# A change to a kernel

A Trainium2 kernel in raw Bass. Each change is traced through the code before it is run; then its result is given, and at the end why.

## The inputs

From the reference program:

~~~python
kernel_name = 'mk_decoder_postln_d2_seqx_r8_7ba2c5'
~~~

The reference program's inputs, by name, type and shape:

~~~text
x: float32 [4, 256, 128]
ctx_512: float32 [4, 1601, 64]
L0_attn_Wq: float32 [128, 128]
L0_attn_bq: float32 [128]
L0_attn_Wk: float32 [128, 128]
L0_attn_bk: float32 [128]
L0_attn_Wv: float32 [128, 128]
L0_attn_bv: float32 [128]
L0_attn_Wo: float32 [128, 128]
L0_attn_bo: float32 [128]
L0_xattn_Wk: float32 [128, 128]
L0_xattn_bk: float32 [128]
L0_xattn_Wq: float32 [128, 128]
L0_xattn_bq: float32 [128]
L0_xattn_Wv: float32 [128, 128]
L0_xattn_bv: float32 [128]
L0_xattn_Wck: float32 [64, 128]
L0_xattn_bck: float32 [128]
L0_xattn_Wcq: float32 [128, 128]
L0_xattn_bcq: float32 [128]
L0_xattn_Wcv: float32 [64, 128]
L0_xattn_bcv: float32 [128]
L0_xattn_Wp: float32 [128, 128]
L0_xattn_bp: float32 [128]
L0_ffn_Wg: float32 [8, 128]
L0_ffn_W1: float32 [8, 256, 128]
L0_ffn_b1: float32 [8, 256]
L0_ffn_W2: float32 [8, 256, 128]
L0_ffn_b2: float32 [8, 256]
L0_ffn_W3: float32 [8, 128, 256]
L0_ffn_b3: float32 [8, 128]
L1_attn_w_in: float32 [128, 256]
L1_attn_b_in: float32 [256]
L1_attn_w_gx: float32 [8, 32, 16]
L1_attn_b_gx: float32 [128]
L1_attn_w_ga: float32 [8, 32, 16]
L1_attn_b_ga: float32 [128]
L1_attn_a_real_param: float32 [128]
L1_attn_a_imag_param: float32 [128]
L1_attn_w_out: float32 [256, 128]
L1_attn_b_out: float32 [128]
L1_xattn_Wq: float32 [128, 128]
L1_xattn_bq: float32 [128]
L1_xattn_Wk: float32 [64, 128]
L1_xattn_bk: float32 [128]
L1_xattn_Wv: float32 [64, 128]
L1_xattn_bv: float32 [128]
L1_ffn_w1_w: float32 [512, 128]
L1_ffn_w1_s: float32 [512]
L1_ffn_w2_w: float32 [512, 128]
L1_ffn_w2_s: float32 [512]
L1_ffn_h1_w: float32 [512, 512]
L1_ffn_h1_s: float32 [512]
L1_ffn_h2_w: float32 [512, 512]
L1_ffn_h2_s: float32 [512]
L1_ffn_w3_w: float32 [128, 512]
L1_ffn_w3_s: float32 [128]
~~~

## The kernel

This version passes the check below. Parts that the changes do not touch are left out, as marked.

~~~python
from contextlib import ExitStack
import numpy as np
import concourse.bass as bass
from concourse import mybir
ALU = mybir.AluOpType
ACT = mybir.ActivationFunctionType
AX = mybir.AxisListType
F32 = mybir.dt.float32
BF16 = mybir.dt.bfloat16
F32R = mybir.dt.float32r
U32 = mybir.dt.uint32
NB, TQ, C = 4, 256, 128
T = NB * TQ
H, HD = 16, 8
TK, CC = 1601, 64
# ... lines 16 to 20 left out
ROWS = 6 * HD
KROWS = ROWS + 2
GROUP = 64
VW = HD + 1
E, DFF = 8, 256
HID = 512
CH = 512
NCH = T // CH
# ... lines 29 to 32 left out
PART_AT = (1, 2, 0)
KPART = (0, 0, 0, 1, 1, 2)
# ... lines 35 to 41 left out
EXP_LN = "natural_log_exp_and_others"
# ... lines 43 to 45 left out
def columns_of(tensor, widths):
    at, views = 0, []
# ... lines 48 to 51 left out
def decoder_program(nc, a, out):
    persistent = ExitStack()
    with persistent:
        def keep(name, shape, dt=F32):
            return persistent.enter_context(nc.sbuf_tensor(name, shape, dt))
# ... lines 57 to 59 left out
        def sems(stack, *names):
            made = [sem_owner[0].enter_context(nc.semaphore(n)) for n in names]
            if sem_owner[0] is first_sems:
                first_named.extend(made)
            return made
        X = keep("X", [C, T])
        R = keep("R", [C, T])
        base = keep("base", [128, a["base"].shape[1]])
        mean_out, averager, ident, biases = columns_of(base, [C, C, 128, len(BIAS_COLUMNS)])
        ctx_t = keep("ctx_t", [128, NB, TK])
        col = {n: biases[:, i:i + 1] for i, n in enumerate(BIAS_COLUMNS)}
        kc_scr = nc.dram_tensor("kc_scr", [NB, 64, 6, 2, TK], BF16).ap()
        xs_scr = {n: nc.dram_tensor(f"{n}_scr", [NB, 64, 6, 2, TQ], BF16).ap() for n in ("ks", "qs", "qc")}
        exp_scr = nc.dram_tensor("exp_scr", [E, 2, 128, 3 * DFF], F32).ap()
# ... lines 74 to 106 stand in the diff
            parts = pe, pe2, act, act2, dve, x_ready
            return (*parts, act_log, act_exp) if apart else parts
        b3 = keep("b3", [E, C])
        later = {n: keep(f"w_{n}", a[n].shape) for n in ("wg", "iota")}
        slots_scope = ExitStack()
        persistent.enter_context(slots_scope)
        def slot(name, shape, dt):
            return slots_scope.enter_context(nc.sbuf_tensor(name, shape, dt))
# ... lines 115 to 121 left out
        def held(scope, name, shape, dt=F32):
            return scope.enter_context(nc.sbuf_tensor(name, shape, dt))
        later.update({n: held(outputs_scope, f"w_{n}", a[n].shape) for n in ("spread", "wp", "wp_all")})
        later["ident"] = ident
        DEN = 4 * 2 * TQ // 128
# ... lines 127 to 139 left out
        with ExitStack() as st:
# ... lines 141 to 156 left out
            s1 = ps[:, 4:8, :].rearrange("p (n e) k -> p n e k", e=2)
# ... lines 158 to 234 left out
            pe_ln, pe_ln2, act_ln, act_ln2, dve_ln, x_ready = ln_parts(st, "ln1", by_chunk[:, :, 0], by_chunk[:, :, 1], g_r,
                                                                       buffers=(qsq, *ln1_buffers))
# ... lines 237 to 255 left out
            with nc.Block() as block:
                @block.sync
                def _(sp):
# ... lines 259 to 264 left out
                    def split_out(kind, b):
# ... lines 266 to 268 left out
                        for part, ready in enumerate(((j_hi, j + 1), (j_mid, j + 1), lows(j))):
                            sp.wait_ge(*ready)
                            for r in range(6):
                                if rows[r] == part:
                                    src = xk[:, part, q] if kind == "ks" else xq[:, PART_AT[part], ("qc", "qs").index(kind), q]
# ... lines 274 to 281 left out
                    def load_split(kind, m):
# ... lines 283 to 285 left out
                        for e in range(2):
                            row = 16 * g + HD * e
                            dst = ks[s][head_rows(e)] if kind == "ks" else qq[s][head_rows(e), ("qc", "qs").index(kind)]
                            src = xs_scr[kind][b, row:row + HD].rearrange("c r j t -> (c r) (j t)")
                            sp.dma_start(dst, src).then_inc(slot_in[s] if kind == "qc" else self_in[s], 16)
                    def max_rows(m):
                        s = m % SLOTS
                        sp.wait_ge(mrow_ready, m + 1)
                        for e in range(2):
                            for part in range(2):
                                at = GROUP * e + ROWS + part
                                sp.dma_start(qq[s][at:at + 1, :, :, :].rearrange("o k j (t q) -> o (k j t) q", t=2),
                                             mrow[s][8 * e:8 * e + 8, part, :]).then_inc(max_in[s], 16)
                    for c in range(NCH):
                        at = slice(c * CH, (c + 1) * CH)
# ... lines 301 to 339 left out
                def _(pool):
# ... lines 341 to 350 left out
                    def parts_out(b):
# ... lines 352 to 355 left out
                        for r in range(6):
                            src = (hi, mid, low)[KPART[r]]
# ... lines 358 to 386 left out
                    def split_slab(i):
# ... lines 388 to 390 left out
                        whole = min(w, TK - c0)
# ... lines 392 to 976 left out
        def right(name, shape, dt=F32):
# ... lines 978 to 981 left out
        up_in, down_in = ([persistent.enter_context(nc.semaphore(f"{n}_in{s}")) for s in range(2)] for n in ("up", "down"))
# ... lines 983 to 985 left out
def emit_rest(nc, a, out, keep, sems, first_sems, first_named, ln_parts, X, R, ctx_t, col, scopes, later, experts, b3,
# ... lines 987 to 989 left out
    def load_up(sp, e, s):
        for part in range(2):
            src = parts_of_all[part, bass.ds(e, 1), :, 0:2 * DFF].rearrange("o p n -> (o p) n")
            sp.dma_start(up_w[s][part][:].bitcast(F32), src).then_inc(up_in[s], 16)
        sp.dma_start(exp_bias[s][:], a["wexp"][bass.ds(e, 1), :, 3 * DFF:].rearrange("o p n -> (o p) n")).then_inc(up_in[s], 16)
    def load_down(sp, e, s):
        for part in range(2):
            src = parts_of_all[part, bass.ds(e, 1), :, 2 * DFF:].rearrange("o p n -> (o p) n")
# ... lines 998 to 1002 left out
    NM = HID // 128
# ... lines 1004 to 1006 left out
    with ExitStack() as st:
        def sb(name, shape, dt=F32):
            return st.enter_context(nc.sbuf_tensor(name, shape, dt))
# ... lines 1010 to 1013 left out
        w12 = sb("w12", [128, 8, 4])
# ... lines 1015 to 1019 left out
        NF = DFF // 128
        comb_bc = [sb(f"comb_bc{s}", [128, T]) for s in range(2)]
        sg = sb("sg", [128, 2, CH])
        hv = sb("hv", [128, 2, CH])
        whole = sb("whole4", [128, 4, CH])
        hh = [sb(f"hh_{part}", [128, 4, CH], F32R) for part in ("high", "low")]
        xa = [sb(f"x4_{part}", [C, T], F32R) for part in ("high", "low")]
        ln_buffers = [sb(f"ln_{n}", [C, T]) for n in ("sq", "ln", "rstd")]
        ps = st.enter_context(nc.psum_tensor("ps4", [128, 8, 512], F32))
        (r_kept, gates, chain, expd, combs, comb_ps, comb_sb, first_ps, stored) = sems(
            st, "r_kept", "gates", "b3_chain", "expd", "combs", "comb_ps", "comb_sb", "first_ps", "stored")
        comb_in = sems(st, "comb_in0", "comb_in1")
        (x_high, x_low, full_done, high_done, later_in, gv_ready, sg_done, hv_done, h_done, w3_done, out_done, r_ready) = sems(
            st, "b4_x_high", "b4_x_low", "b4_full", "b4_high", "b4_later", "gv_ready", "sg_done", "hv_done", "h_done", "w3_done", "moe_out", "b4_r")
        pe_ln2_c, pe_ln2_v, act_ln2_c, act_ln2_v, dve_ln2, x2_ready = ln_parts(
            st, "ln2", ps[:, 4:6, :], ps[:, 6:8, :], r_kept, buffers=ln_buffers, first=1)
        pe_ln, pe_ln2, act_ln, act_ln2, dve_ln, x_ready = ln_parts(
# ... lines 1037 to 1039 left out
        tiles = [(f, c) for f in range(NF) for c in range(NCH)]
        NT = len(tiles)
        with nc.Block() as block:
# ... lines 1043 to 1074 left out
            def _(pe):
# ... lines 1076 to 1099 left out
                def passes(o, weight, x, start):
                    pe.matmul(o, weight[0], x[0], start=start, stop=False, skip_group_check=True)
                    pe.matmul(o, weight[0], x[1], start=False, stop=False, skip_group_check=True)
                    return pe.matmul(o, weight[1], x[0], start=False, stop=True, skip_group_check=True)
                def up(i, s, k):
                    f, c = tiles[k]
                    done = i * (2 * NT) + (s * NT + k + 1)
                    pe.wait_ge(sg_done, done)
                    pe.wait_ge(hv_done, done)
                    for m in range(2):
                        at = m * DFF + f * 128
                        last = passes(ps[:, 2 * m + k % 2, :], [w[:, at:at + 128] for w in up_w[s]],
                                      [x[:, c * CH:(c + 1) * CH] for x in xa], True)
                    last.then_inc(gv_ready, 1)
# ... lines 1114 to 1151 left out
            def _(act):
                act.sem_inc(sg_done, GV_FREE)
                def x_part(c):
                    at = slice(c * CH, (c + 1) * CH)
# ... lines 1156 to 1164 left out
                def gate(i, s, k):
# ... lines 1166 to 1168 left out
                    act.activation(sg[:, k % 2, :], ps[:, k % 2, :], ACT.Silu,
                                   bias=exp_bias[s][:, f:f + 1]).then_inc(sg_done, 1)
# ... lines 1171 to 1195 left out
            def _(dve):
                dve.sem_inc(r_kept, NCH)
                dve.sem_inc(hv_done, GV_FREE)
                def x_part(c):
                    at = slice(c * CH, (c + 1) * CH)
# ... lines 1201 to 1241 left out
                def gated(i, s, k):
                    f, c = tiles[k]
                    dve.wait_ge(sg_done, i * (2 * NT) + (GV_FREE + s * NT + k + 1))
                    dve.scalar_tensor_tensor(out=hv[:, k % 2, :], in0=ps[:, 2 + k % 2, :],
                                             scalar=exp_bias[s][:, NF + f:NF + f + 1],
                                             in1=sg[:, k % 2, :], op0=ALU.add, op1=ALU.mult).then_inc(hv_done, 1)
# ... lines 1248 to 1284 left out
                for c in range(NCH):
                    dve.tensor_tensor(R[:, c * CH:(c + 1) * CH], ps[:, 4 + c, :], X[:, c * CH:(c + 1) * CH],
                                      ALU.add).then_inc(r_ready, 1)
# ... lines 1288 to 1290 left out
    with ExitStack() as st:
        def sb(name, shape, dt=F32):
            return st.enter_context(nc.sbuf_tensor(name, shape, dt))
# ... lines 1294 to 1305 left out
        high_w, low_w = ({n: sb(f"{part}_{n}", a[n].shape, F32R) for n in FFN_WEIGHTS} for part in ("high", "low"))
        with ExitStack() as whole_scope:
            ffn_w = {n: whole_scope.enter_context(nc.sbuf_tensor(f"w_{n}", a[n].shape, F32))[:] for n in ("w12", "w3")}
        hidden_parts = [sb(f"hidden{i}", [128, NM, CH], F32R) for i in range(3)]
        ln_buffers = [sb(f"ln456_{n}", [C, T]) for n in ("sq", "ln", "rstd")]
# ... lines 1311 to 1315 left out
        ps = st.enter_context(nc.psum_tensor("ps5", [128, 8, 512], F32))
        s1, s2, o_ps, fin = ps[:, 0:4, :], ps[:, 4:6, :], ps[:, 6, :], ps[:, 7, :]
# ... lines 1318 to 1321 left out
        pe_ln4, pe_ln4_v, act_ln4, act_ln4_v, dve_ln4, x4_ready = ln_parts(st, "ln4", ps[:, 6:8, :], ps[:, 0:2, :], r4_ready,
                                                                           buffers=ln_buffers)
# ... lines 1324 to 1330 left out
        nm = sb("nm6", [128, 2 * NB])
        nm_b = sb("nm_b6", [128, 2 * NB])
        rden, att = (later["carry"][:, i * 2 * TQ:(i + 1) * 2 * TQ].rearrange("p (s q) -> p s q", s=2) for i in range(2))
        (q_ps, q_sb, qk_ps, qk_sb, s1_ready, s1_red, row_ps, row_sb, s2_ready, exp_done, av_done, o_sb, fin_ps,
# ... lines 1335 to 1341 stand in the diff
        MAJOR_AT = {b: (2, 3) if b == 0 else (0, 2) for b in range(NB - 1)}
        xa = [[up_w[c][part] for c in range(NCH)] for part in range(2)]
        place = [[over_context(ctx_2, n, F32R) for n in range(2)], hidden_parts[1:],
                 [hidden_parts[0], qk[:].rearrange("p i n -> p (i n)").rearrange("p (m n) -> p m n", m=NM)]]
# ... lines 1346 to 1375 stand in the diff
                for n in ffn_w:
                    pool.dma_start(ffn_w[n], a[n]).then_inc(ffn_in, 16)
                pool.wait_ge(ffn_in, 16 * len(ffn_w))
                for k, (c, m) in enumerate(tiles):
                    pool.wait_ge(high_done, k + 1)
                    pool.tensor_tensor(ha[c][1][:, m, :], whole[:, k % 4, :], ha[c][0][:, m, :],
                                       ALU.subtract).then_inc(ha_done, 1)
            @block.tensor
            def _(pe):
                for c in range(NCH):
                    for i in range(2):
                        pe.matmul(ps[:, 2 * c + i, :], win[:, i, :], X[:, c * CH:(c + 1) * CH],
                                  start=True, stop=True).then_inc(xh, 1)
                for c in range(NCH):
                    pe.wait_ge(xh_sb, 2 * c + 2)
                    for i in range(2):
                        for half, x in enumerate(("xre", "xim")):
# ... lines 1393 to 1401 left out
                pe.matmul(ps[:, 0, C:C + 1], wk[:], col["bq6"], start=True, stop=True).then_inc(qk_w_ps, 1)
# ... lines 1403 to 1409 left out
                def query_products(c, bank):
                    pe.wait_ge(x4_ready, c + 1)
                    pe.matmul(ps[:, bank, :], qk_w[:, 0:C], X[:, c * CH:(c + 1) * CH], start=True, stop=True).then_inc(qk_ps, 1)
# ... lines 1413 to 1418 left out
                def queries(c, bank):
                    pe.matmul(ps[:, bank, :], wq[:], X[:, c * CH:(c + 1) * CH], start=True, stop=True).then_inc(q_ps, 1)
# ... lines 1421 to 1432 left out
                def max_row(b):
                    pe.wait_ge(nm_done, b + 1)
                    if b >= 2:
                        pe.wait_ge(att_done, b - 1)
                    if b == 1:
                        pe.wait_ge(bkq_sb, NCH)
# ... lines 1439 to 1445 left out
                def scores_t(b, p):
                    k = b * PAIRS + p
                    pe.wait_ge(filled, k + 1)
                    at = slice(b * TQ, (b + 1) * TQ)
# ... lines 1450 to 1456 left out
                def outputs(b, p):
                    k = b * PAIRS + p
                    pe.wait_ge(exp_done, k + 1)
                    for t in range(2 * p, min(2 * p + 2, NKT)):
                        m = 128 if t < NKT - 1 else KLAST
                        side = slice(CC * (t % 2), CC * (t % 2 + 1))
# ... lines 1463 to 1465 left out
                def passes(o, weight, m, x, first, last):
                    high, low = (w[:, m * 128:(m + 1) * 128] for w in weight)
                    pe.matmul(o, high, x[0], start=first, stop=False)
                    pe.matmul(o, high, x[1], start=False, stop=False)
                    return pe.matmul(o, low, x[0], start=False, stop=last)
                def up(k):
                    c, m = tiles[k]
# ... lines 1473 to 1484 stand in the diff
                pe.wait_ge(chain[0], INPUTS + 1)
                keep_clock(8)
                state_products(0, range(4))
                keep_clock(2)
# ... lines 1489 to 1507 left out
                for b in range(NB):
                    for p in range(PAIRS):
                        if p + 1 < PAIRS:
# ... lines 1511 to 1517 left out
                        if b == 0 and p == 3:
                            pe.wait_ge(qk_sb, NCH)
                            queries(1, 7)
                        if b == 0 and p == 4:
                            bias_products(1, 7)
                        if b + 1 < NB and p in MAJOR_AT[b]:
                            query_major(b + 1, MAJOR_AT[b].index(p))
# ... lines 1525 to 1534 stand in the diff
                        scores_t(b + 1, 0)
                    if b == NB - 1:
                        up(0)
                    pe.wait_ge(o_sb, b + 1)
                    if b:
                        pe.wait_ge(att_done, b)
                    pe.matmul(fin[:, 0:TQ], wv[:], osb[:, b % 2, :], start=True, stop=True)
                    pe.wait_ge(added, (PAIRS - 1) * (b + 1))
# ... lines 1543 to 1576 stand in the diff
                act.activation(sp_[:, 0:1], col["a_real"], ACT.Abs).then_inc(act_chain, 1)
                act.wait_ge(act_chain, 1)
                act.activation(sp_[:, 1:2], sp_[:, 0:1], ACT.Exp, scale=-1.0).then_inc(act_chain, 1)
                act.wait_ge(act_chain, 2)
                act.activation(sp_[:, 2:3], sp_[:, 1:2], ACT.Ln, bias=col["one"]).then_inc(spc, 1)
                for c in range(NCH):
                    for i, (dst, b) in enumerate((("xre", "b_in0"), ("xim", "b_in1"))):
                        act.wait_ge(xh, 2 * c + i + 1)
                        act.activation(v[dst][:, c * CH:(c + 1) * CH], ps[:, 2 * c + i, :], ACT.Identity,
                                       bias=col[b]).then_inc(xh_sb, 1)
                for c in range(NCH):
                    for i, (dst, b) in enumerate((("gx", "bgx"), ("ga", "bga"))):
                        act.wait_ge(gate_ps, 2 * c + i + 1)
                        act.activation(v[dst][:, c * CH:(c + 1) * CH], ps[:, 4 + 2 * c + i, :], ACT.Sigmoid,
                                       bias=col[b]).then_inc(gate_sb, 1)
                act.preload_act_table_set(EXP_LN)
                act.wait_ge(spd, 1)
                for c in range(NCH):
                    s = slice(c * CH, (c + 1) * CH)
                    act.wait_ge(gate_sb, 2 * c + 2)
                    act.activation(v["nrm"][:, s], v["ga"][:, s], ACT.Exp, scale=sp_[:, 6:7]).then_inc(mags, 1)
                    act.activation(v["mag"][:, s], v["ga"][:, s], ACT.Exp, scale=sp_[:, 5:6]).then_inc(mags, 1)
# ... lines 1599 to 1603 left out
                for c in range(NCH):
# ... lines 1605 to 1607 left out
                    act.activation(v["s"][:, s], v["tau"][:, s], ACT.Sin, scale=PI).then_inc(trig, 1)
                    act.wait_ge(act_chain, 2 * c + 3)
                    act.activation(v["c"][:, s], v["tk"][:, s], ACT.Sin, scale=-PI, bias=col["half_pi"]).then_inc(trig, 1)
                    act.wait_ge(trig, 3 * c + 1)
                    act.activation(v["sq"][:, s], v["s"][:, s], ACT.Square).then_inc(act_chain, 1)
                    act.wait_ge(act_chain, 2 * c + 4)
                    act.activation(v["cs"][:, s], v["sq"][:, s], ACT.Identity, scale=-2.0, bias=col["one"]).then_inc(trig, 1)
# ... lines 1615 to 1619 left out
                def queries(c, bank):
                    act.wait_ge(q_ps, c + 1)
                    act.activation(q[:, c * CH:(c + 1) * CH], ps[:, bank, :], ACT.Identity, bias=col["bq6"]).then_inc(q_sb, 1)
                queries(0, 5)
                def weight_high_part(i):
                    if i == LOADED:
                        act.wait_ge(ffn_in, 16 * len(ffn_w))
                    act.activation(pieces[i][1], pieces[i][0], ACT.Copy).then_inc(weight_high, 1)
                def shifts(k):
# ... lines 1629 to 1631 left out
                    if k < 2:
                        act.wait_ge(*((qk_sb, 1), (r4_ready, NCH))[k])
# ... lines 1634 to 1639 left out
                for b in range(NB):
                    for p in range(PAIRS):
                        k = b * PAIRS + p
                        act.wait_ge(s2_ready, k + 1)
                        if k >= RING:
                            act.wait_ge(av_done, k - RING + 1)
                            before, step = divmod(k - RING, PAIRS)
                            act.wait_ge(added, (PAIRS - 1) * before + max(step, 1))
                        m, w = (128, 2 * TQ) if p < PAIRS - 1 or NKT % 2 == 0 else (KLAST, TQ)
                        act.activation(prob[0:m, k % RING].rearrange("p i q -> p (i q)")[:, 0:w], s2[0:m, k % 2, 0:w],
                                       ACT.Exp).then_inc(exp_done, 1)
                        if p < PAIRS - 2:
                            shifts(k + 2)
                        for i in HIGH_AT.get((b, p), ()):
                            weight_high_part(i)
                        if b == 0 and p == 0:
                            act_ln4(1)
                        if b == 0 and p == 1:
# ... lines 1658 to 1666 stand in the diff
                            shifts((b + 1) * PAIRS + p)
                act.preload_act_table(ACT.Silu)
                for k, (c, m) in enumerate(tiles):
# ... lines 1670 to 1703 stand in the diff
                dve.tensor_scalar(sp_[:, 3:4], col["a_real"], 0.0, None, ALU.max).then_inc(spe, 1)
                dve.wait_ge(spe, 1)
                dve.tensor_tensor(sp_[:, 4:5], sp_[:, 3:4], sp_[:, 2:3], ALU.add).then_inc(spe, 1)
                dve.wait_ge(spe, 2)
                dve.tensor_scalar(sp_[:, 5:6], sp_[:, 4:5], -8.0, None, ALU.mult)
                dve.tensor_scalar(sp_[:, 6:7], sp_[:, 4:5], -16.0, None, ALU.mult).then_inc(spd, 1)
                count = [0] * NCH
# ... lines 1711 to 1740 left out
                def norms(c):
# ... lines 1742 to 1744 left out
                    dve.tensor_scalar(w["t2"], w["nrm"], -1.0, 1.0, ALU.mult, ALU.add).then_inc(nrm_in, 1)
# ... lines 1746 to 1793 left out
                def output(c):
                    dve.wait_ge(states_ps, c + 1)
                    dve.scalar_tensor_tensor(out=R[:, c * CH:(c + 1) * CH], in0=ps[:, 4 + c, :], scalar=col["b_out"],
                                             in1=X[:, c * CH:(c + 1) * CH], op0=ALU.add, op1=ALU.add).then_inc(r4_ready, 1)
                def split_x(c):
                    at = slice(c * CH, (c + 1) * CH)
                    dve.wait_ge(x5_ready, c + 1)
                    dve.tensor_copy(xa[0][c][:], X[:, at]).then_inc(x_split, 1)
                    dve.wait_ge(x_split, 2 * c + 1)
                    dve.tensor_tensor(xa[1][c][:], X[:, at], xa[0][c][:], ALU.subtract).then_inc(x_split, 1)
                def split_qk(c, bank):
                    at = slice(c * CH, (c + 1) * CH)
                    dve.wait_ge(qk_ps, c + 1)
                    dve.tensor_scalar(qk_high[:, at], ps[:, bank, :], qk_w[:, C:C + 1], None, ALU.add).then_inc(qk_part, 1)
                    dve.wait_ge(qk_part, c + 1)
                    dve.scalar_tensor_tensor(out=qk_low[:, at], in0=ps[:, bank, :], scalar=qk_w[:, C:C + 1], in1=qk_high[:, at],
                                             op0=ALU.add, op1=ALU.subtract).then_inc(qk_sb, 1)
                def add(b, p):
                    k = b * PAIRS + p
                    dve.wait_ge(exp_done, k + 1)
                    if p == 1:
                        if b >= 2:
                            dve.wait_ge(fin_ps, b - 1)
                        dve.tensor_tensor(total[:, b % 2], prob[:, (k - 1) % RING], prob[:, k % RING], ALU.add).then_inc(added, 1)
                    elif p:
                        dve.wait_ge(added, (PAIRS - 1) * b + p - 1)
                        rows, sides = (slice(0, 128), slice(0, 2)) if p < PAIRS - 1 else (slice(0, KLAST), slice(0, 1))
                        dve.tensor_tensor(total[rows, b % 2, sides], total[rows, b % 2, sides], prob[rows, k % RING, sides],
                                          ALU.add).then_inc(added, 1)
                def bias_part(c, bank):
                    dve.wait_ge(bkq_ps, c + 1)
                    dve.tensor_copy(bkq[:, NB * c:NB * (c + 1)], ps[:, bank, BKQ_AT:BKQ_AT + NB]).then_inc(bkq_sb, 1)
                def maxima(b, tiles):
                    for t in tiles:
# ... lines 1828 to 1831 left out
                        dve.tensor_reduce(nm[:, n:n + 1], s1[:].rearrange("p b n -> p (b n)")[:, 0:TK], AX.X, ALU.max,
                                          negate=True).then_inc(s1_red, 1)
                    if t:
                        dve.wait_ge(bkq_sb, 1 + b // (NB // NCH))
                        dve.wait_ge(s1_red, n + 1)
                        dve.tensor_tensor(nm_b[:, n - 1:n + 1], nm[:, n - 1:n + 1], bkq[:, n - 1:n + 1],
                                          ALU.subtract).then_inc(nm_done, 1)
                def weight_low_part(i):
                    dve.wait_ge(weight_high, i + 1)
                    dve.tensor_tensor(pieces[i][2], pieces[i][0], pieces[i][1], ALU.subtract).then_inc(split, 1)
# ... lines 1842 to 1847 stand in the diff
                phases(1)
                inputs(0)
                states(0)
                turned_back(0)
# ... lines 1852 to 1856 left out
                turned_back(1, first=False)
                row(0)
                output(1)
                for b in range(NB):
                    for p in range(PAIRS):
                        if b + 1 < NB and p == PAIRS - 1:
                            row(b + 1)
                        add(b, p)
                        for i in LOW_AT.get((b, p), ()):
                            weight_low_part(i)
                        if b == 0 and p == 1:
                            dve_ln4(1)
                        if b == 0 and p == 2:
                            split_qk(1, 7)
                        if b == 0 and p == 4:
# ... lines 1872 to 1882 stand in the diff
                    dve.tensor_tensor(att[:, b % 2, :], fin[:, 0:TQ], rden[:, b % 2, :], ALU.mult).then_inc(att_done, 1)
                    dve.wait_ge(att_done, b + 1)
                    s = slice(b * TQ, (b + 1) * TQ)
                    last = dve.scalar_tensor_tensor(out=R[:, s], in0=att[:, b % 2, :], scalar=col["bv6"], in1=X[:, s],
# ... lines 1887 to 1904 stand in the diff
                        if m == 0 and place_read[c]:
                            dve.wait_ge(*place_read[c])
                        high, low = (part[:, m, :] for part in dst[c])
# ... lines 1908 to 1923 stand in the diff
BIAS_COLUMNS = ("bq0", "bk0", "bo0", "bks", "bqs", "bqc", "bp", "eps", "a_real", "one", "b_in0", "b_in1", "bgx", "bga",
                "half_pi", "a_imag", "b_out", "bq6", "bk6", "bv6", *[f"{n}_{m}" for n in ("s1", "s2", "sh1", "sh2") for m in range(4)], "s3")
def laid_out(i):
    f = {k: np.asarray(v) for k, v in i.items()}
    f4 = np.float32
    order = np.array([8 * (4 * g + 2 * e + j) + c for g in range(4) for e in range(2) for c in range(8) for j in range(2)])
# ... lines 1930 to 1938 left out
    def rows_below(*parts):
        height = sum(p.shape[0] for p in parts)
# ... lines 1941 to 1945 left out
    def value_bias(name):
        bias = value_columns(f[name][None])
# ... lines 1948 to 1993 left out
    columns = {
# ... lines 1995 to 2000 left out
    for n, src in (("s1", "w1_s"), ("s2", "w2_s"), ("sh1", "h1_s"), ("sh2", "h2_s")):
# ... lines 2002 to 2017 left out
~~~

## The check

Each version is built for the chip and then run in the instruction-level simulator with its race detector on. The run must end, and the outputs must be finite and agree with the reference within bounds. A version can fail by a data race, a semaphore race, a deadlock, NaN or inf, wrong values, a read of memory that it has not written, or a refusal by the build. The simulator fills memory that was never written with NaN and refuses most reads of bytes that still belong to an earlier tile.

## Change 1, to the kernel above

~~~diff
--- before.py
+++ after.py
@@ -74,33 +74,36 @@
         comb_scr = nc.dram_tensor("comb_scr", [E, T], F32).ap()
         rden_scr = nc.dram_tensor("rden_scr", [NU, 4, 2 * TQ], F32).ap()
         ctx_scr = nc.dram_tensor("ctx_scr", [2, CC, NB, TKE], F32).ap()
-        def ln_parts(stack, tag, psum_c, psum_v, r_ready, apart=False, buffers=None, first=0):
+        def ln_parts(stack, tag, psum_c, psum_v, r_ready, apart=False, buffers=None, first=0, spans=None):
             sq, lnv, rstd = buffers or [stack.enter_context(nc.sbuf_tensor(f"{tag}_{n}", [C, T], F32)) for n in ("sq", "ln", "rstd")]
             centred, squared, var_ready, lnv_ready, rstd_ready, x_ready = sems(
                 stack, *[f"{tag}_{n}" for n in ("centred", "squared", "var", "lnv", "rstd", "x")])
+            columns = spans or [slice(c * CH, (c + 1) * CH) for c in range(NCH)]
+            if not spans:
+                psum_c, psum_v = ([p[:, c, :] for c in range(p.shape[1])] for p in (psum_c, psum_v))
             def pe(c):
                 nc.tensor.wait_ge(r_ready, c + 1)
-                nc.tensor.matmul(psum_c[:, c, :], mean_out, R[:, c * CH:(c + 1) * CH],
+                nc.tensor.matmul(psum_c[c], mean_out, R[:, columns[c]],
                                  start=True, stop=True).then_inc(centred, 1)
             def pe2(c):
                 nc.tensor.wait_ge(squared, c + 1 - first)
-                nc.tensor.matmul(psum_v[:, c, :], averager, sq[:, c * CH:(c + 1) * CH],
+                nc.tensor.matmul(psum_v[c], averager, sq[:, columns[c]],
                                  start=True, stop=True).then_inc(var_ready, 1)
             def act(c):
                 nc.scalar.wait_ge(centred, c + 1 - first)
-                nc.scalar.activation(sq[:, c * CH:(c + 1) * CH], psum_c[:, c, :], ACT.Square).then_inc(squared, 1)
+                nc.scalar.activation(sq[:, columns[c]], psum_c[c], ACT.Square).then_inc(squared, 1)
             def act_log(c):
-                s = slice(c * CH, (c + 1) * CH)
+                s = columns[c]
                 nc.scalar.wait_ge(var_ready, c + 1 - first)
-                nc.scalar.activation(lnv[:, s], psum_v[:, c, :], ACT.Ln, bias=col["eps"]).then_inc(lnv_ready, 1)
+                nc.scalar.activation(lnv[:, s], psum_v[c], ACT.Ln, bias=col["eps"]).then_inc(lnv_ready, 1)
             def act_exp(c):
-                s = slice(c * CH, (c + 1) * CH)
+                s = columns[c]
                 nc.scalar.wait_ge(lnv_ready, c + 1 - first)
                 nc.scalar.activation(rstd[:, s], lnv[:, s], ACT.Exp, scale=-0.5).then_inc(rstd_ready, 1)
             def dve(c):
-                s = slice(c * CH, (c + 1) * CH)
+                s = columns[c]
                 nc.vector.wait_ge(rstd_ready, c + 1 - first)
-                nc.vector.tensor_tensor(X[:, s], psum_c[:, c, :], rstd[:, s], ALU.mult).then_inc(x_ready, 1)
+                nc.vector.tensor_tensor(X[:, s], psum_c[c], rstd[:, s], ALU.mult).then_inc(x_ready, 1)
             def act2(c):
                 act_log(c)
                 act_exp(c)
@@ -1335,7 +1338,7 @@
          drec, added, att_done, r_ready, split, ffn_in, bkq_sb, nm_done, filled, qk_part, weight_high, bkq_ps) = sems(st, *[f"b6_{n}" for n in (
              "q_ps", "q_sb", "qk_ps", "qk_sb", "s1_ready", "s1_red", "row_ps", "row_sb", "s2_ready", "exp_done",
              "av_done", "o_sb", "fin_ps", "drec", "added", "att_done", "r", "split", "ffn_in", "bkq_sb", "nm_done", "filled", "qk_part", "weight_high", "bkq_ps")])
-        pe_ln5, pe_ln5_v, act_ln5, act_ln5_v, dve_ln5, x5_ready = ln_parts(st, "ln5", s1[:, 0:2, :], s1[:, 2:4, :], r_ready,
+        pe_ln5, pe_ln5_v, act_ln5, act_ln5_v, dve_ln5, x5_ready = ln_parts(st, "ln5", ps[:, 0:7:6, :], ps[:, 2:8:5, :], r_ready,
                                                                    buffers=ln_buffers)
         PAIRS = (NKT + 1) // 2
         BKQ_AT = 256
@@ -1346,30 +1349,35 @@
         def by_512(weight):
             whole = weight.rearrange("p i n -> p (i n)")
             return [whole[:, i * 512:(i + 1) * 512] for i in range(whole.shape[1] // 512)]
-        order = ("h1w", "w12", "w3", "h2w")
+        order = ("h1w", "w12", "h2w", "w3")
         whole_w = {**in_context, **ffn_w}
         pieces = [piece for n in order for piece in zip(by_512(whole_w[n]), by_512(high_w[n][:]), by_512(low_w[n][:]))]
         split_by = {n: sum(len(by_512(whole_w[k])) for k in order[:i + 1]) for i, n in enumerate(order)}
         LOADED = split_by["h1w"]
-        HIGH_AT = {(1, 0): (0,), (1, 2): (1,), (1, 4): (2,), (2, 0): (3,), (2, 2): (4,), (3, 0): (5,), (3, 1): (6,)}
-        LOW_AT = {(1, 1): (0,), (1, 3): (1,), (1, 5): (2,), (2, 1): (3,), (2, 3): (4,), (3, 1): (5,), (3, 2): (6,)}
+        HIGH_AT = {(1, 0): (0,), (1, 2): (1,), (1, 4): (2,), (2, 0): (3,), (2, 2): (4,), (2, 4): (5,)}
+        LOW_AT = {(1, 1): (0,), (1, 3): (1,), (1, 5): (2,), (2, 1): (3,), (2, 3): (4,), (2, 5): (5,)}
         ha, hb, hc = (place[0], place[1]), (place[2], place[0]), (place[1], place[2])
         whole = over_context(ctx_t, 0, F32)
         sg = total[:].rearrange("p s i q -> p s (i q)")
-        UP, H1, H2, Y = ((0, 2), (4, 5), (6, 7)), (1, 3), (6, 7), (0, 2)
+        UP = ((0, 2), (4, 5), (1, 3), (0, 2), (1, 3), (6, 7), (0, 2), (1, 3))
+        UP_FREED = (None, None, None, 1, 3, None, 4, 5)
+        H1, H2 = (4, 5, 0, 2), (6, 7)
+        ends = [slice(0, CH), slice(CH, CH + CH // 2), slice(CH + CH // 2, 2 * CH)]
+        Y, LN6_C, LN6_V = ([ps[:, bank, 0:end.stop - end.start] for bank, end in zip(banks, ends)]
+                           for banks in ((0, 2, 0), (4, 5, 7), (1, 3, 6)))
         (x_split, full_done, high_done, g1_done, g2_done, up_ps, sg_done, ha_done, h1_ps, hb_done, h2_ps, hc_done, y_ps, r7_ready, stored) = sems(
             st, *[f"b7_{n}" for n in ("x_split", "full_done", "high_done", "g1_done", "g2_done", "up_ps", "sg_done", "ha_done", "h1_ps", "hb_done", "h2_ps", "hc_done", "y_ps",
                                       "r", "stored")])
         pe_ln, pe_ln2, act_ln, _, dve_ln, x_ready, act_log, act_exp = ln_parts(
-            st, "ln6", ps[:, 4:6, :], ps[:, 6:8, :], r7_ready, apart=True, buffers=ln_buffers)
+            st, "ln6", LN6_C, LN6_V, r7_ready, apart=True, buffers=ln_buffers, spans=ends)
         tiles = [(c, m) for c in range(NCH) for m in range(NM)]
         with nc.Block() as block:
             @block.sync
             def _(sp):
-                for c in range(NCH):
+                for c, end in enumerate(ends):
                     sp.wait_ge(x_ready, c + 1)
-                    sp.dma_start(out[:, c * CH:(c + 1) * CH], X[:, c * CH:(c + 1) * CH]).then_inc(stored, 16)
-                sp.wait_ge(stored, 16 * NCH)
+                    sp.dma_start(out[:, end], X[:, end]).then_inc(stored, 16)
+                sp.wait_ge(stored, 16 * len(ends))
             @block.gpsimd
             def _(pool):
                 pool.wait_ge(states_ps, NCH)
@@ -1473,12 +1481,10 @@
                     pe.wait_ge(x_split, 2 * c + 2)
                     if k == 0:
                         pe.wait_ge(split, split_by["w12"])
-                    if k == 2:
-                        pe.wait_ge(att_done, NB)
-                    if k >= len(UP):
-                        pe.wait_ge(full_done, k - len(UP) + 1)
+                    if UP_FREED[k]:
+                        pe.wait_ge(full_done, UP_FREED[k])
                     for i in range(2):
-                        done = passes(ps[:, UP[k % len(UP)][i], :], (high_w["w12"][:, i, :], low_w["w12"][:, i, :]), m,
+                        done = passes(ps[:, UP[k][i], :], (high_w["w12"][:, i, :], low_w["w12"][:, i, :]), m,
                                       [part[c][:] for part in xa], True, True)
                     done.then_inc(up_ps, 1)
                 pe.wait_ge(gate_sb, 2 * NCH)
@@ -1525,10 +1531,10 @@
                         outputs(b, p)
                         if b + 1 < NB and p == PAIRS - 2:
                             max_row(b + 1)
-                        if b == NB - 1 and p == 0:
+                        if b == NB - 2 and p == 4:
                             pe.wait_ge(s1_red, 2 * NB)
                             pe_ln5(0)
-                        if b == NB - 1 and p == 2:
+                        if b == NB - 2 and p == PAIRS - 2:
                             pe_ln5_v(0)
                     if b + 1 < NB:
                         pe.wait_ge(row_sb, b + 2)
@@ -1543,34 +1549,66 @@
                     for i in range(2):
                         last = pe.matmul(fin[:, TQ:2 * TQ], ones[:], total[:, b % 2, i, :], start=(i == 0), stop=(i == 1))
                     last.then_inc(fin_ps, 1)
-                for k in range(1, len(tiles)):
+                def hidden_part(name, src, bank, k, i):
+                    c, m = tiles[k]
+                    return passes(ps[:, bank, :], (high_w[name][:, i, :], low_w[name][:, i, :]), m,
+                                  [part[:, i, :] for part in src[c]], i == 0, i == NM - 1)
+                def first_hidden(k):
+                    pe.wait_ge(ha_done, NM * (tiles[k][0] + 1))
+                    if k < 4:
+                        pe.wait_ge(full_done, 7)
+                    else:
+                        pe.wait_ge(g1_done, k - 3)
+                    for i in range(NM):
+                        done = hidden_part("h1w", ha, H1[k % 4], k, i)
+                    done.then_inc(h1_ps, 1)
+                def second_hidden(k):
+                    pe.wait_ge(hb_done, NM * (tiles[k][0] + 1))
+                    if k >= 2:
+                        pe.wait_ge(g2_done, k - 1)
+                    for i in range(NM):
+                        done = hidden_part("h2w", hb, H2[k % 2], k, i)
+                    done.then_inc(h2_ps, 1)
+                def last_layer(n):
+                    end = ends[n]
+                    c = end.start // CH
+                    at = slice(end.start - c * CH, end.stop - c * CH)
+                    for i in range(NM):
+                        pe.wait_ge(hc_done, NM * c + i + 1)
+                        done = passes(Y[n], (high_w["w3"][:, i, :], low_w["w3"][:, i, :]), 0,
+                                      [part[:, i, at] for part in hc[c]], i == 0, i == NM - 1)
+                    done.then_inc(y_ps, 1)
+                up(1)
+                up(2)
+                pe_ln5(1)
+                up(3)
+                pe_ln5_v(1)
+                pe.wait_ge(full_done, 2)
+                for i in range(NM):
+                    pe.wait_ge(ha_done, i + 1)
+                    for k in range(2):
+                        done = hidden_part("h1w", ha, H1[k], k, i)
+                        if i == NM - 1:
+                            done.then_inc(h1_ps, 1)
+                for k in range(NM, len(tiles)):
                     up(k)
-                    if k == 1:
-                        pe_ln5(1)
-                    if k == 2:
-                        pe_ln5_v(1)
-                def hidden(name, src, src_ready, banks, emptied, ready):
-                    for k, (c, m) in enumerate(tiles):
-                        pe.wait_ge(src_ready, NM * (c + 1))
-                        if k >= 2:
-                            pe.wait_ge(emptied, k - 1)
-                        for i in range(NM):
-                            done = passes(ps[:, banks[k % 2], :], (high_w[name][:, i, :], low_w[name][:, i, :]), m,
-                                          [part[:, i, :] for part in src[c]], i == 0, i == NM - 1)
-                        done.then_inc(ready, 1)
-                hidden("h1w", ha, ha_done, H1, g1_done, h1_ps)
+                for k in range(2, len(tiles)):
+                    first_hidden(k)
                 pe.wait_ge(split, split_by["h2w"])
-                hidden("h2w", hb, hb_done, H2, g2_done, h2_ps)
-                for c in range(NCH):
-                    pe.wait_ge(hc_done, NM * (c + 1))
-                    for i in range(NM):
-                        done = passes(ps[:, Y[c], :], (high_w["w3"][:, i, :], low_w["w3"][:, i, :]), 0,
-                                      [part[:, i, :] for part in hc[c]], i == 0, i == NM - 1)
-                    done.then_inc(y_ps, 1)
+                for k in range(6):
+                    second_hidden(k)
+                pe.wait_ge(split, split_by["w3"])
+                last_layer(0)
+                second_hidden(6)
                 pe_ln(0)
+                second_hidden(7)
+                pe_ln2(0)
+                last_layer(1)
+                last_layer(2)
                 pe_ln(1)
-                pe_ln2(0)
+                pe_ln(2)
                 pe_ln2(1)
+                pe_ln2(2)
             @block.scalar
             def _(act):
                 act.preload_act_table_set(EXP_LN)
@@ -1658,9 +1696,9 @@
                             act_ln4_v(1)
                         if b == 0 and p == 3:
                             queries(1, 7)
+                        if b == NB - 2 and p == PAIRS - 2:
+                            act_ln5(0)
                         if b == NB - 1 and p == 0:
-                            act_ln5(0)
-                        if b == NB - 1 and p == 2:
                             act_ln5_v(0)
                     if b + 1 < NB:
                         for p in range(2):
@@ -1670,34 +1708,38 @@
                     act.wait_ge(up_ps, k + 1)
                     if k >= 2:
                         act.wait_ge(full_done, k - 1)
-                    act.activation(sg[:, k % 2, :], ps[:, UP[k % len(UP)][0], :], ACT.Silu, scale=col[f"s1_{m}"]).then_inc(sg_done, 1)
-                    if k == 1:
+                    act.activation(sg[:, k % 2, :], ps[:, UP[k][0], :], ACT.Silu, scale=col[f"s1_{m}"]).then_inc(sg_done, 1)
+                    if k == 2:
                         act_ln5(1)
+                    if k == 3:
                         act.preload_act_table_set(EXP_LN)
                         act_ln5_v(1)
                         act.preload_act_table(ACT.Silu)
                 act.preload_act_table(ACT.Gelu)
                 def gelus(scale, banks, ready, done, read, read_before):
                     for k, (c, m) in enumerate(tiles):
+                        if scale == "sh2" and k == 7:
+                            act_ln(0)
                         act.wait_ge(ready, k + 1)
                         if k >= 4:
                             act.wait_ge(read, k - 3)
                         else:
                             act.wait_ge(*read_before[k])
-                        act.activation(whole[:, k % 4, :], ps[:, banks[k % 2], :], ACT.Gelu,
+                        act.activation(whole[:, k % 4, :], ps[:, banks[k % len(banks)], :], ACT.Gelu,
                                        scale=col[f"{scale}_{m}"]).then_inc(done, 1)
-                        if scale == "sh1" and k < NM:
-                            weight_high_part(split_by["w3"] + k)
+                        if scale == "sh1" and k <= NM:
+                            weight_high_part(split_by["w12"] + k)
                 gelus("sh1", H1, h1_ps, g1_done, hb_done, [(ha_done, 5 + k) for k in range(4)])
                 gelus("sh2", H2, h2_ps, g2_done, hc_done, [(hb_done, 5 + k) for k in range(4)])
-                act.preload_act_table_set("natural_log")
-                act_ln(0)
+                act.preload_act_table_set(EXP_LN)
+                act_log(0)
+                act_exp(0)
                 act_ln(1)
-                act_log(0)
+                act_ln(2)
                 act_log(1)
-                act.preload_act_table_set(EXP_LN)
-                act_exp(0)
                 act_exp(1)
+                act_log(2)
+                act_exp(2)
             @block.vector
             def _(dve):
                 dve.wait_ge(spc, 1)
@@ -1842,6 +1884,16 @@
                 def row(b):
                     dve.wait_ge(row_ps, b + 1)
                     dve.tensor_copy(shift[:, b % 2, :], fin[:, 0:TQ]).then_inc(row_sb, 1)
+                def gated(k):
+                    c, m = tiles[k]
+                    dve.wait_ge(sg_done, k + 1)
+                    if k >= 4:
+                        dve.wait_ge(ha_done, k - 3)
+                    dve.scalar_tensor_tensor(out=whole[:, k % 4, :], in0=ps[:, UP[k][1], :],
+                                             scalar=col[f"s2_{m}"], in1=sg[:, k % 2, :], op0=ALU.mult,
+                                             op1=ALU.mult).then_inc(full_done, 1)
+                    dve.wait_ge(full_done, k + 1)
+                    dve.tensor_copy(ha[c][0][:, m, :], whole[:, k % 4, :]).then_inc(high_done, 1)
                 phases(0)
                 norms(0)
                 norms(1)
@@ -1872,11 +1924,13 @@
                             bias_part(1, 7)
                         if b + 1 < NB and p in MAJOR_AT[b]:
                             maxima(b + 1, (MAJOR_AT[b].index(p),))
-                        if b == NB - 1 and p == 3:
+                        if b == NB - 1 and p == 1:
                             dve_ln5(0)
                             split_x(0)
                     dve.wait_ge(av_done, PAIRS * (b + 1))
                     dve.tensor_copy(osb[:, b % 2, :], o_ps[:, 0:TQ]).then_inc(o_sb, 1)
+                    if b == NB - 1:
+                        gated(0)
                     dve.wait_ge(fin_ps, b + 1)
                     dve.reciprocal(rden[:, b % 2, :], fin[:, TQ:2 * TQ]).then_inc(drec, 1)
                     dve.wait_ge(drec, b + 1)
@@ -1887,18 +1941,15 @@
                                                     op0=ALU.add, op1=ALU.add)
                     if b % 2:
                         last.then_inc(r_ready, 1)
-                for k, (c, m) in enumerate(tiles):
-                    if k == 2:
+                for k in range(1, len(tiles)):
+                    if k == NM:
                         dve_ln5(1)
                         split_x(1)
-                    dve.wait_ge(sg_done, k + 1)
-                    if k >= 4:
-                        dve.wait_ge(ha_done, k - 3)
-                    dve.scalar_tensor_tensor(out=whole[:, k % 4, :], in0=ps[:, UP[k % len(UP)][1], :],
-                                             scalar=col[f"s2_{m}"], in1=sg[:, k % 2, :], op0=ALU.mult,
-                                             op1=ALU.mult).then_inc(full_done, 1)
-                    dve.wait_ge(full_done, k + 1)
-                    dve.tensor_copy(ha[c][0][:, m, :], whole[:, k % 4, :]).then_inc(high_done, 1)
+                    gated(k)
+                def residual6(n):
+                    dve.wait_ge(y_ps, n + 1)
+                    dve.scalar_tensor_tensor(out=R[:, ends[n]], in0=Y[n], scalar=col["s3"],
+                                             in1=X[:, ends[n]], op0=ALU.mult, op1=ALU.add).then_inc(r7_ready, 1)
                 def split_layer(dst, done, ready, base_count, place_read):
                     for k, (c, m) in enumerate(tiles):
                         dve.wait_ge(ready, k + 1)
@@ -1908,16 +1959,17 @@
                         dve.tensor_copy(high, whole[:, k % 4, :]).then_inc(high_done, 1)
                         dve.wait_ge(high_done, base_count + k + 1)
                         dve.tensor_tensor(low, whole[:, k % 4, :], high, ALU.subtract).then_inc(done, 1)
-                        if dst is hb and k < NM:
-                            weight_low_part(split_by["w3"] + k)
+                        if dst is hb and k <= NM:
+                            weight_low_part(split_by["w12"] + k)
+                        if dst is hc and k == 5:
+                            residual6(0)
                 split_layer(hb, hb_done, g1_done, len(tiles), [None, (h1_ps, NM)])
                 split_layer(hc, hc_done, g2_done, 2 * len(tiles), [(h1_ps, 2 * NM), (h2_ps, NM)])
-                for c in range(NCH):
-                    dve.wait_ge(y_ps, c + 1)
-                    dve.scalar_tensor_tensor(out=R[:, c * CH:(c + 1) * CH], in0=ps[:, Y[c], :], scalar=col["s3"],
-                                             in1=X[:, c * CH:(c + 1) * CH], op0=ALU.mult, op1=ALU.add).then_inc(r7_ready, 1)
                 dve_ln(0)
+                residual6(1)
+                residual6(2)
                 dve_ln(1)
+                dve_ln(2)
 FOR_BLOCK_3 = ("spread", "wp", "wp_all", "wg", "iota")
 LATER = ("win", "wgate", "wout", "carry", "wq6", "wq6_t", "wk6", "wv6", "ones6", "ctx_k")
 FFN_WEIGHTS = ("w12", "h1w", "h2w", "w3")
~~~

### Trace

1. Hunks in order.
   - `ln_parts`: gains `spans`; indexing moves to `psum_c[c]` and `columns[c]`.
   - ln5: moves to `ps[:, 0:7:6, :]` (banks 0, 6) and `ps[:, 2:8:5, :]` (banks 2, 7).
   - `order`: becomes h1w, w12, h2w, w3. `HIGH_AT`/`LOW_AT` lose piece 6. `UP`, `UP_FREED`, `H1`, `Y` and the LN6 banks are new. The store runs over three `ends`.
   - PE: `up` waits on `UP_FREED`; ln5(0) moves to b=2; first and second hidden layers, last layer and ln6 are interleaved.
   - ACT: ln5 moves; `gelus` takes `len(banks)`; `weight_high_part(split_by["w12"] + k)` runs for `k <= NM`.
   - DVE: `gated(k)` is split out and `gated(0)` runs early; `residual6` is new; `weight_low_part(split_by["w12"] + k)` runs for `k <= NM`.

2. ln5(0). Does bank 0 still hold score maxima at b=2, p=4? `pe.wait_ge(s1_red, 2 * NB)` needs 8. `MAJOR_AT[2]` is (0, 2), so DVE issues the last two reductions at p=0 and p=2 of b=2. The wait is reachable and orders the write. With TK=1601 there are 13 key tiles and PAIRS is 7, so PAIRS-2 is 5. ACT runs `act_ln5(0)` after exp (2,5), and PE reaches `pe_ln5_v(0)` after outputs (2,5). No cycle. `dve_ln5(0)` at (3,1) follows `act_ln5_v(0)` at (3,0).

3. `up(k)` banks. `up(0)` writes banks 0 and 2 after `x_split` 2, which follows DVE's read of bank 0; bank 2 was read by the Ln earlier in that chain. `up(1)` writes 4 and 5 after every exp that `outputs` waited for. `up(2)` writes 1 and 3 after s1_red 8. `up(3)` reuses 0/2 with full_done 1, and `up(4)` reuses 1/3 with full_done 3. `up(5)` writes 6/7 with no `UP_FREED`; its `x_split` 4 follows `dve_ln5(1)`'s read of bank 6 and the Ln read of bank 7. `up(6)` and `up(7)` use full_done 4 and 5, the release of tiles 3 and 4. All close.

4. Early `gated(0)`. Can DVE block PE? PE issues `up(0)` before `pe.wait_ge(o_sb, b + 1)`; DVE increments o_sb before `gated(0)`; ACT's Silu 0 needs only up_ps 1. The total/sg alias: Silu 0 writes `total[:,0]`, last read for b=2, and up_ps 1 comes from a later PE matmul; the Trainium skill's TensorE page says matmuls complete in program order. Silu 1 waits up_ps 2, after the b=3 sums. No cycle or overlap.

5. ACT and ln5(1). PE order is up(1), up(2), pe_ln5(1), up(3), pe_ln5_v(1). ACT runs `act_ln5(1)` after Silu 2 and the variance part after Silu 3. Both prerequisites are issued by then. `dve_ln5(1)` before `gated(4)` precedes x_split 4, which `up(4)` needs. The early hidden loop waits ha_done 1 to 4, reachable from gated 0 to 3. No deadlock.

6. Piece counts. w12 is used as two rows of 512 columns, so two pieces (4 KiB per partition). The old tables covered pieces 0 to 6 for h1w, w12 and w3, and the old tail split NM=4 h2w pieces. So h1w has 4 pieces, w12 has 2, w3 has 1 (2 KiB), h2w has 4. New numbering: h1w 0-3, w12 4-5, h2w 6-9, w3 10. `HIGH_AT` covers 0-5, and `k <= NM` covers 6-10. Counts agree; `split_by["w3"]` is 11 and is reached at hb step 4.

7. When is the unsplit w3 read, and are its bytes still its own? The unsplit copies are made by `with ExitStack() as whole_scope:` holding `ffn_w = {... for n in ("w12", "w3")}`. That scope ends, and the next printed line is `hidden_parts = [sb(f"hidden{i}", [128, NM, CH], F32R) for i in range(3)]`. Scoped allocation gives the released bytes to the next tensors: relative to the scope's start, w12 is at 0 to 4 KiB, w3 at 4 to 6 KiB, and `hidden_parts[0]`, 8 KiB, at 0 to 8 KiB. Row m of `hidden_parts[0]` is 2 KiB, so m=2 is exactly w3's copy.

8. Who writes `hidden_parts[0]`? `place[2]` is `[hidden_parts[0], qk...]` and `hb = (place[2], place[0])`, so `hb[0][0]` is it. In `split_layer(hb, ...)`, step k=2 (c=0, m=2) runs `dve.tensor_copy(high, whole[:, k % 4, :])` into row 2. Its only cross-engine gate is `dve.wait_ge(ready, k + 1)`, g1_done 3; `place_read[0]` is None.

9. Who reads w3? Formerly piece 6, at ACT (3,1) and DVE (3,2), before any hb write. Now ACT reads it in `gelus("sh1", ...)` after Gelu k=4: `act.activation(pieces[i][1], pieces[i][0], ACT.Copy)` with i=10. DVE reads it in `weight_low_part(10)` at hb step 4, two steps after its own overwrite.

10. Does something order ACT's read of piece 10 against DVE's row-2 write? ACT before it waits h1_ps 5 and hb_done 1 (`read, k - 3` with k=4). hb_done 1 covers hb step 0 only. h1_ps 5 comes from `first_hidden(4)`, which waits ha_done 8 and g1_done 1; neither covers DVE's step 2. In the other direction, DVE step 2 waits g1_done 3, which ACT raises before Gelu 3. Nothing orders the pair. Were the ACT read to win by timing, DVE's low-part read would still find hidden values, and w3's low part would be wrong.

11. Could h2w suffer likewise? It lies in `in_context`; its placement is left out, and it was already split in this loop. The earlier w12 pieces are read at (2,2) to (2,5), well before hb. Only w3 moved past its overwriter.

12. Tail. `H1` tiles 2 and 3 wait full_done 7, which covers banks 0/2. Y[0] follows hb_done 8. Y[2] reuses bank 0 after hc_done 8, past `residual6(0)` on DVE. LN6 banks 7 and 6 for the third span come after hc_done 8, hence after the H2 Gelus. r7_ready 1 comes at hc step 5, before `pe_ln(0)` is needed. ACT's `act_ln(0)` before Gelu 7 follows `pe_ln(0)`, which precedes `second_hidden(7)` on PE. No deadlock.

13. Ranking. On the printed scopes the w3 copy shares bytes with row 2 of `hidden_parts[0]`. The first fault is the unordered pair, ACT read of w3 against DVE write of hb row 2, visible to a race detector whatever the timing. Wrong w3 parts follow from the same overlap but are met later, at the output. The build and the waits look sound, so a data race is forecast.

Verdict before the run: it fails with a data race (chance of passing: 5 in 100).

### Result

The version read memory that it had not written, or went out of bounds.

~~~text
RuntimeError: Attempt to read data for sbuf tensor w_w3 (id: 143) accessed memory that's potentially conflicting with
  - hidden0 (line 1296, 
~~~

## Trying a fix

Steps 7 to 10 found it: `w_w3` is the unsplit copy read as piece 10, and `hidden0` is `hb[0][0]`, overwritten first. The message is cut after `line 1296`. Piece 6's old place, before any `hb` write, supplies the missing order without more SBUF.

~~~diff
--- before.py
+++ after.py
@@ -1350,11 +1350,11 @@
             whole = weight.rearrange("p i n -> p (i n)")
             return [whole[:, i * 512:(i + 1) * 512] for i in range(whole.shape[1] // 512)]
-        order = ("h1w", "w12", "h2w", "w3")
+        order = ("h1w", "w12", "w3", "h2w")
         whole_w = {**in_context, **ffn_w}
         pieces = [piece for n in order for piece in zip(by_512(whole_w[n]), by_512(high_w[n][:]), by_512(low_w[n][:]))]
         split_by = {n: sum(len(by_512(whole_w[k])) for k in order[:i + 1]) for i, n in enumerate(order)}
         LOADED = split_by["h1w"]
-        HIGH_AT = {(1, 0): (0,), (1, 2): (1,), (1, 4): (2,), (2, 0): (3,), (2, 2): (4,), (2, 4): (5,)}
-        LOW_AT = {(1, 1): (0,), (1, 3): (1,), (1, 5): (2,), (2, 1): (3,), (2, 3): (4,), (2, 5): (5,)}
+        HIGH_AT = {(1, 0): (0,), (1, 2): (1,), (1, 4): (2,), (2, 0): (3,), (2, 2): (4,), (2, 4): (5,), (3, 1): (6,)}
+        LOW_AT = {(1, 1): (0,), (1, 3): (1,), (1, 5): (2,), (2, 1): (3,), (2, 3): (4,), (2, 5): (5,), (3, 2): (6,)}
         ha, hb, hc = (place[0], place[1]), (place[2], place[0]), (place[1], place[2])
         whole = over_context(ctx_t, 0, F32)
@@ -1728,6 +1728,6 @@
                         act.activation(whole[:, k % 4, :], ps[:, banks[k % len(banks)], :], ACT.Gelu,
                                        scale=col[f"{scale}_{m}"]).then_inc(done, 1)
-                        if scale == "sh1" and k <= NM:
-                            weight_high_part(split_by["w12"] + k)
+                        if scale == "sh1" and k < NM:
+                            weight_high_part(split_by["w3"] + k)
                 gelus("sh1", H1, h1_ps, g1_done, hb_done, [(ha_done, 5 + k) for k in range(4)])
                 gelus("sh2", H2, h2_ps, g2_done, hc_done, [(hb_done, 5 + k) for k in range(4)])
@@ -1960,6 +1960,6 @@
                         dve.wait_ge(high_done, base_count + k + 1)
                         dve.tensor_tensor(low, whole[:, k % 4, :], high, ALU.subtract).then_inc(done, 1)
-                        if dst is hb and k <= NM:
-                            weight_low_part(split_by["w12"] + k)
+                        if dst is hb and k < NM:
+                            weight_low_part(split_by["w3"] + k)
                         if dst is hc and k == 5:
                             residual6(0)
~~~

ACT reads w3 at (3, 1) and DVE at (3, 2), after `weight_high` 7, so both reads precede the first `hb` write. The tail then splits pieces 7 to 10, and `split_by["h2w"]` is 11, reached at `hb` step 3. No allocation grows. The risk is a second fault in the later bank reuse or the interleaved tail, which the first run stopped before reaching; the printed waits there appear to close. Chance of passing: 85 in 100.

The patched version passed the check.

The run confirms that splitting `w3` before the `hb` writes clears the refused read, and that the rest of the change passes; the patched version was not run on a chip. It is a cure, since both reads now come before the overwrite. It gives up splitting `w3` last and the shorter `HIGH_AT` and `LOW_AT`. Allocating the `w3` copy outside `whole_scope` should also serve if SBUF has room; that was not tried. No hunk was tested alone.

## Why change 1 failed

The deciding rule comes from the stated check and the message, which names `w_w3` and `hidden0`: most reads are refused once their bytes belong to another tensor. Before the change, VectorE's read preceded every overwrite on its own queue, and ScalarE's read preceded them through `dve.wait_ge(weight_high, i + 1)`.

A chip would be harmed (not run): VectorE writes row m = 2, which by the printed order of allocation lies over the unsplit copy, two steps before it reads that copy for the low part, so that part comes from hidden values.

The trace in hindsight. Step 13 went wrong: "The first fault is the unordered pair ... visible to a race detector whatever the timing". It took the race detector to speak first. The stated check also "refuses most reads of bytes that still belong to an earlier tile", and here the refusal concerns ownership between two named tensors over the same bytes. Step 9 already had a read that no schedule saves: VectorE's `weight_low_part(10)`, on the same queue as the write and after it. A fault that is certain on every schedule should have been set beside the race. Step 13 called the consequence "Wrong w3 parts", which the refusal forestalls. The printed part of the message does not name the engine whose read was refused; ScalarE's read of piece 10 comes before VectorE's and may have been the one.

Step 10's claim that nothing orders ScalarE's read holds for the printed waits.

To carry over. When a change delays the last read of a tensor whose scope has closed, find the first write that another tensor makes over its bytes; if the read is bound to come after it through a wait, expect the ownership refusal rather than a race report.
